# A change to a kernel

A Trainium2 kernel in Tile. Each change is traced through the code before it is run; then its result is given, and at the end why.

## The inputs

From the reference program:

~~~python
kernel_name = 'mk_conv_preact_d4_conv_nchw64_d9e0af'
~~~

The reference program's inputs, by name, type and shape:

~~~text
x: float32 [16, 64, 128, 128]
L0_conv_conv_w: float32 [64, 64]
L2_conv_W: float32 [64, 64, 3, 3]
L2_conv_b: float32 [64]
L3_conv_w_bin: float32 [64, 64, 3, 3]
L3_conv_w1x1: float32 [64, 64, 1, 1]
L3_conv_b1x1: float32 [64]
L3_conv_gamma: float32 [64]
L3_conv_beta: float32 [64]
~~~

## The kernel

This version passes the check below.

~~~python
from contextlib import ExitStack
import numpy as np
import concourse.bass as bass
import concourse.tile as tile
from concourse import mybir
from concourse._compat import with_exitstack
F32 = mybir.dt.float32
AF = mybir.ActivationFunctionType
ALU = mybir.AluOpType
AX = mybir.AxisListType
B, C, H, W = 16, 64, 128, 128
P = 128
HW = H * W
HH = H // 2
NP = H // 2
R = 8
NS = HH // R
EARLY = 3
CP = 4
GN_EPS = 1e-5
BN_EPS = 1e-5
TO_SLOTS = [(0, 0, 1, 0), (0, 1, 0, 0), (0, 1, 1, 1), (1, 0, 0, 1), (1, 0, 1, 2), (1, 1, 0, 2)]
TO_PAIRS = [(0, 0, 0, 1), (0, 0, 1, 0), (0, 1, 0, 0), (1, 0, 1, 2), (1, 1, 0, 2), (1, 1, 1, 1)]
PLANE = NP * W
def single(table, n):
    for o in range(2):
        planes = [i for m, i, half, _ in table if (m, half) == (n, o)]
        if len(planes) == 1:
            return o, planes[0]
NAMES = [("I", P), ("same", P), ("hsame", P), ("gavg", P), ("gmean", P), ("bnavg", P), ("Id", C), ("q", 1),
         ("keep0", 1), ("keep1", 1), ("left", 1), ("right", 1), ("I3", 3 * P), ("lower", 1), ("upper", 1)]
AT = {}
K_END = 0
for _n, _w in NAMES:
    AT[_n] = (K_END, K_END + _w)
    K_END += _w
class InOrder:
    def __init__(self, tc, engine):
        self.tc, self.engine = tc, engine
    def __getattr__(self, name):
        call = getattr(self.engine, name)
        def ordered(*args, **kwargs):
            return self.tc.keep_in_program_order(call(*args, **kwargs))
        return ordered
def constants():
    k = np.zeros((P, K_END), np.float32)
    p = np.arange(P)
    ch = p % C
    def put(name, a):
        k[:, AT[name][0]:AT[name][1]] = a
    same = ch[:, None] == ch[None, :]
    pair = ch[:, None] // 2 == ch[None, :] // 2
    put("I", np.eye(P))
    put("same", same)
    put("hsame", 0.5 * same)
    put("gavg", 0.25 * pair)
    put("gmean", pair / (2.0 * HW))
    put("bnavg", (ch[:, None] == (p // 2)[None, :]) / (B * HW))
    put("Id", ch[:, None] == np.arange(C)[None, :])
    put("q", 0.25)
    put("keep0", (~((ch >= C // 4) & (ch < C // 2)))[:, None])
    put("keep1", (~(ch < C // 4))[:, None])
    left, right = ch < C // 4, (ch >= C // 4) & (ch < C // 2)
    put("left", left[:, None])
    put("right", right[:, None])
    put("I3", np.concatenate([np.eye(P) * m[:, None] for m in (left, ~left & ~right, right)], axis=1))
    put("lower", (p < C)[:, None])
    put("upper", (p >= C)[:, None])
    return k
@with_exitstack
def tile_kernel(ctx: ExitStack, tc: tile.TileContext, x, cw_h, w2_t, b2, wbin_t, w1_t, b1, gamma, beta, consts, out):
    nc = tc.nc
    pe, dve, act, sp, pool = (InOrder(tc, e) for e in (nc.tensor, nc.vector, nc.scalar, nc.sync, nc.gpsimd))
    PSUM = bass.MemoryType.PSUM
    cpool = ctx.enter_context(tc.tile_pool(name="cpool", bufs=1))
    dram = ctx.enter_context(tc.tile_pool(name="dram", bufs=1, space=bass.MemoryType.DRAM))
    small = ctx.enter_context(tc.tile_pool(name="small", bufs=4))
    kc = cpool.tile([P, K_END], F32, name="kc")
    nc.sync.dma_start(kc, consts)
    def k(name):
        return kc[:, AT[name][0]:AT[name][1]]
    def load_const(src, shape, name):
        t = cpool.tile(shape, F32, name=name)
        nc.sync.dma_start(t, src)
        return t
    cwh = load_const(cw_h, [P, C], "cwh")
    b2_sb = load_const(b2, [P, 1], "b2_sb")
    b1_sb = load_const(b1, [P, 1], "b1_sb")
    gamma_sb = load_const(gamma, [P, 1], "gamma_sb")
    beta_sb = load_const(beta, [P, 1], "beta_sb")
    bn_sum = cpool.tile([P, B * NS], F32, name="bn_sum")
    bn_sq = cpool.tile([P, B * NS], F32, name="bn_sq")
    x2_d = [dram.tile([W + (2 * C + 1) * PLANE], F32, name=f"x2_d{b}") for b in range(B)]
    x3_d = [dram.tile([C * HW], F32, name=f"x3_d{b}") for b in range(B)]
    y_d = [dram.tile([C * HW], F32, name=f"y_d{b}") for b in range(B)]
    def flat(ap):
        return ap.rearrange("p j w -> p (j w)")
    def halves(d, h, r0, n):
        v = d[0:C * HW].rearrange("(c r) -> c r", r=HW)
        return v[:, (h * HH + r0) * W:(h * HH + r0 + n) * W]
    def pairs(d, s):
        return d.rearrange("(c j s w) -> c j s w", j=NP, s=2, w=W)[:, :, s, :]
    def planes(d, shift=0):
        return d[W + shift:W + shift + 2 * C * PLANE].rearrange("(p j w) -> p j w", j=NP, w=W)
    with ExitStack() as ph:
        wpool = ph.enter_context(tc.tile_pool(name="wpool", bufs=1))
        xin = ph.enter_context(tc.tile_pool(name="xin", bufs=2))
        work = ph.enter_context(tc.tile_pool(name="work", bufs=2))
        ring = ph.enter_context(tc.tile_pool(name="ring", bufs=2))
        stp = ph.enter_context(tc.tile_pool(name="stp", bufs=2))
        ps_two = ph.enter_context(tc.tile_pool(name="ps_two", bufs=2, space=PSUM))
        ps_one = ph.enter_context(tc.tile_pool(name="ps_one", bufs=1, space=PSUM))
        ps_po = ph.enter_context(tc.tile_pool(name="ps_po", bufs=1, space=PSUM))
        ps_g = ph.enter_context(tc.tile_pool(name="ps_g", bufs=1, space=PSUM))
        ps_sm = ph.enter_context(tc.tile_pool(name="ps_sm", bufs=1, space=PSUM))
        def sv(name, n=1):
            return small.tile([P, n], F32, tag=name, name=name)
        def cols(o):
            return slice(o * C, (o + 1) * C)
        last = [1]
        def small_product(dst, wt, src):
            for o in (1 - last[0], last[0]):
                pe.matmul(dst[cols(o)], wt[:, cols(o)], src, start=True, stop=True)
            last[0] = o
        bank = ps_sm.tile([P, 512], F32, name="bank")
        turn = [0]
        def sm(n, rows=P):
            if n > 8:
                return bank[0:rows, P:P + n]
            turn[0] = (turn[0] + 1) % 16
            return bank[0:rows, 8 * turn[0]:8 * turn[0] + n]
        xw = wpool.tile([P, W // 2, C + 1, 2], F32, name="xw")
        nc.gpsimd.memset(xw[:, :, C, :], 1.0)
        xh = wpool.tile([P, 3, R + 2, W + 2], F32, name="xh")
        nc.gpsimd.memset(xh, 0.0)
        junk = wpool.tile([P, R * W], mybir.dt.bfloat16, name="junk")
        wbd = wpool.tile([P, P], F32, name="wbd")
        nc.gpsimd.memset(wbd, 0.0)
        w2 = wpool.tile([P, 3, 3, P], F32, name="w2")
        w3 = wpool.tile([P, 3, 3, P], F32, name="w3")
        nc.gpsimd.memset(w2, 0.0)
        nc.gpsimd.memset(w3, 0.0)
        for slot, i, o, ky in TO_SLOTS:
            nc.scalar.dma_start(w2[i * C:(i + 1) * C, slot, :, o * C:(o + 1) * C], w2_t[:, ky])
        wm = wpool.tile([P, 3, P], F32, name="wm")
        for n in range(2):
            o = 1 - single(TO_SLOTS, n)[0]
            nc.vector.tensor_copy(wm[:, :, cols(o)], w2[:, n, :, cols(o)])
        w0 = wpool.tile([P, P], F32, name="w0")
        nc.gpsimd.memset(w0, 0.0)
        wb = work.tile([P, R + 1, W + 2], F32, tag="u", name="wb")
        wb = flat(wb)[0:C, 0:9 * C].rearrange("p (y x c) -> p y x c", y=3, x=3)
        w1 = work.tile([P, R, W + 2], F32, tag="e", name="w1", bufs=1)[0:C, 0, 0:C]
        nc.scalar.dma_start(wb, wbin_t)
        nc.scalar.dma_start(w1, w1_t)
        for ky in range(3):
            pw = sm(3 * C, rows=C).rearrange("p (k c) -> p k c", k=3)
            for kx in range(3):
                nc.tensor.matmul(pw[:, kx, :], wb[:, ky, kx, :], w1, start=True, stop=True)
            for slot, i, o, kk in TO_PAIRS:
                if kk == ky:
                    nc.vector.tensor_copy(w3[i * C:(i + 1) * C, slot, :, o * C:(o + 1) * C], pw)
        packed = {}
        for name, w, table in (("pk2", w2, TO_SLOTS), ("pk3", w3, TO_PAIRS)):
            nc.vector.tensor_add(w[:, 2], w[:, 0], w[:, 1])
            packed[name] = wpool.tile([P, 2, C], F32, name=name)
            for n in range(2):
                o, i = single(table, n)
                for kx, half in ((1, i), (0, 1 - i)):
                    nc.vector.tensor_copy(
                        packed[name][half * C:(half + 1) * C, n], w[i * C:(i + 1) * C, n, kx, o * C:(o + 1) * C]
                    )
        diffs, twins = {}, {}
        for name in ("d2", "d3"):
            diffs[name] = wpool.tile([P, 2, CP, W + 2], F32, name=name)
            nc.gpsimd.memset(diffs[name], 0.0)
            twins[name] = wpool.tile([P, 2, CP, W + 2], F32, name=f"q{name}")
            nc.gpsimd.memset(twins[name], 0.0)
        chains = []
        def tick():
            for c in list(chains):
                if next(c, chains) is chains:
                    chains.remove(c)
        def rstd(mE, eps):
            me = sv("me", 2)
            dve.tensor_copy(me, mE)
            nv = sv("nv")
            dve.scalar_tensor_tensor(nv, me[:, 0:1], me[:, 0:1], me[:, 1:2], op0=ALU.mult, op1=ALU.subtract)
            var = sv("var")
            dve.tensor_scalar(var, nv, -1.0, eps, op0=ALU.mult, op1=ALU.add)
            sd = sv("sd")
            act.activation(sd, var, AF.Sqrt)
            yield
            r0 = sv("r0")
            dve.reciprocal(r0, sd)
            e = sv("e")
            dve.scalar_tensor_tensor(e, var, r0, r0, op0=ALU.mult, op1=ALU.mult)
            dve.tensor_scalar(e, e, -0.5, 1.5, op0=ALU.mult, op1=ALU.add)
            r = sv("r")
            dve.tensor_mul(r, r0, e)
            return r, me[:, 0:1]
        def coefficients(st, put, back=None):
            s2 = sv("s2", 2)
            dve.tensor_reduce(s2, st, axis=AX.X, op=ALU.add)
            yield
            pm = sm(2)
            small_product(pm, k("gmean"), s2)
            yield
            r, mean = yield from rstd(pm, GN_EPS)
            co = sv("co", 2) if back is None else sv("co2", 6)
            dve.tensor_copy(co[:, 0:1], r)
            dve.scalar_tensor_tensor(co[:, 1:2], mean, -1.0, r, op0=ALU.mult, op1=ALU.mult)
            if back is not None:
                dve.reciprocal(co[:, 2:3], r)
                dve.tensor_mul(co[:, 3:4], co[:, 2:3], k("left"))
                dve.tensor_mul(co[:, 4:5], co[:, 2:3], k("right"))
                dve.tensor_add(co[:, 5:6], mean, back)
            put(co)
        lead = {}
        def gram_chain(b, pg):
            gs = stp.tile([P, C + 1], F32, tag="gs", name=f"gs_{b}", bufs=1)
            dve.tensor_copy(gs, pg)
            if b > 1:
                yield
            gd = sm(C + 1)
            small_product(gd, k("same"), gs)
            yield
            g = stp.tile([P, C + 1], F32, tag="g", name=f"g_{b}", bufs=1)
            dve.tensor_scalar_mul(g, gd, 1.0 / HW)
            mu = g[:, C:C + 1]
            st = sv("st0", 2)
            dve.tensor_copy(st[:, 0:1], mu)
            junk0 = stp.tile([P, C], F32, tag="junk0", name=f"junk0_{b}", bufs=1)
            dve.scalar_tensor_tensor(
                junk0, g[:, 0:C], 1.0, k("Id"), op0=ALU.mult, op1=ALU.mult, accum_out=st[:, 1:2]
            )
            if b > 1:
                yield
            pm = sm(2)
            small_product(pm, k("gavg"), st)
            yield
            r, mean = yield from rstd(pm, GN_EPS)
            vv = sv("vv", 5)
            dve.tensor_scalar_mul(vv[:, 0:1], mu, -1.0)
            dve.tensor_sub(vv[:, 1:2], mu, mean)
            dve.tensor_copy(vv[:, 2:3], mu)
            dve.tensor_sub(vv[:, 3:4], mu, mean)
            dve.tensor_scalar_mul(vv[:, 4:5], mean, -1.0)
            if b > 1:
                yield
            pr = sm(2 * P, rows=2)
            pe.matmul(pr[:, 0:P], vv[:, 0:2], k("hsame"), start=True, stop=True)
            pe.matmul(pr[:, P:2 * P], vv[:, 2:4], k("hsame"), start=True, stop=True)
            yield
            rw = stp.tile([2, 2 * P], F32, tag="rw", name=f"rw_{b}", bufs=1)
            dve.tensor_copy(rw, pr)
            if b > 1:
                yield
            pc = sm(C)
            pe.matmul(pc, rw[:, 0:P], rw[:, P:P + C], start=True, stop=True)
            yield
            cs = stp.tile([P, 2, C], F32, tag="cs", name=f"cs_{b}", bufs=1)
            for s in range(2):
                dve.tensor_add(cs[:, s, :], pc, g[:, 0:C])
            rc = stp.tile([P, C], F32, tag="rc", name=f"rc_{b}", bufs=1)
            dve.tensor_scalar(rc, cwh, r, 0.5, op0=ALU.mult, op1=ALU.mult)
            csf = cs.rearrange("p s c -> p (s c)")
            if b > 1:
                yield
            pq = sm(C)
            small_product(pq, csf, rc)
            yield
            r2 = sv("r2")
            dve.tensor_mul(r2, r, r)
            for s in range(2):
                rows = slice(s * C, (s + 1) * C)
                dve.tensor_scalar_mul(wbd[rows, rows], pq[rows], r2[rows])
            ad = stp.tile([P, C], F32, tag="ad", name=f"ad_{b}", bufs=1)
            dve.scalar_tensor_tensor(ad, pq, r2, k("Id"), op0=ALU.mult, op1=ALU.add)
            abd = stp.tile([P, P], F32, tag="abd", name=f"abd_{b}", bufs=EARLY + 3)
            dve.tensor_add(abd, wbd, k("I"))
            if b > 1:
                yield
            pd = sm(C + 3)
            small_product(pd[:, 0:C], csf, ad)
            small_product(pd[:, C:C + 2], abd, vv[:, 2:4])
            small_product(pd[:, C + 2:C + 3], wbd, vv[:, 4:5])
            yield
            pp = stp.tile([P, 2, C], F32, tag="pp", name=f"pp_{b}", bufs=1)
            for s in range(2):
                dve.tensor_mul(pp[:, s, :], pd[:, 0:C], ad)
            av = sv("av", 3)
            dve.tensor_copy(av, pd[:, C:C + 3])
            if b > 1:
                yield
            pk = sm(1)
            small_product(pk, pp.rearrange("p s c -> p (s c)"), k("q"))
            yield
            bias = sv("bias")
            dve.tensor_copy(bias, av[:, 2:3])
            st1 = sv("st1", 2)
            dve.tensor_add(st1[:, 0:1], av[:, 0:1], bias)
            t = sv("t1")
            dve.scalar_tensor_tensor(t, av[:, 1:2], av[:, 1:2], pk, op0=ALU.mult, op1=ALU.subtract)
            dve.scalar_tensor_tensor(
                st1[:, 1:2], st1[:, 0:1], st1[:, 0:1], t, op0=ALU.mult, op1=ALU.subtract
            )
            if b > 1:
                yield
            pm = sm(2)
            small_product(pm, k("gavg"), st1)
            yield
            r, mean = yield from rstd(pm, GN_EPS)
            co = stp.tile([P, 4], F32, tag="co1", name=f"co1_{b}", bufs=EARLY + 3)
            dve.tensor_copy(co[:, 0:1], r)
            dve.tensor_sub(co[:, 1:2], bias, mean)
            dve.tensor_mul(co[:, 1:2], co[:, 1:2], r)
            dve.reciprocal(co[:, 2:3], r)
            dve.tensor_copy(co[:, 3:4], mean)
            lead[b] = abd, co
        class Gram:
            first, last = 0, NS + 1
            def __init__(self, b):
                self.b, self.xr, self.w = b, {}, 0
            def at(self, i, q):
                b = self.b
                CG = C // 8
                if i < NS:
                    if q == 0 and i != 1:
                        for m in range(i + (1 if i == 2 else 2) if i else 0, min(i + 3, NS)):
                            t = xin.tile([P, CG, W], F32, tag="xr", name=f"xr_{b}_{m}", bufs=3)
                            sp.dma_start(t, x[b].rearrange("c h w -> h c w")[:, m * CG:(m + 1) * CG, :])
                            self.xr[m] = t
                    if q == 3 and i > 0:
                        for m in (0, 1) if i == 1 else (i,):
                            act.copy(
                                xw[:, :, m * CG:(m + 1) * CG, :].rearrange("p w c t -> p c w t"),
                                self.xr.pop(m).rearrange("p c (w t) -> p c w t", t=2),
                            )
                    return
                n = 4 * (i - NS) + q
                if n == 0:
                    self.pg = ps_g.tile([P, CP, W], F32, tag="g", name=f"pg_{b}")[:, 0, 0:C + 1]
                for _ in range(22 if n < 4 else 20 if n < 6 else 0):
                    w = self.w
                    s = w % 2
                    pe.matmul(
                        self.pg[s * C:(s + 1) * C, :], xw[:, w // 2, 0:C, s], xw[:, w // 2, :, s],
                        start=(w < 2), stop=(w >= W - 2),
                    )
                    last[0] = s
                    self.w += 1
                if n == 6:
                    chains.append(gram_chain(b, self.pg))
        lo, hi = slice(0, C), slice(C, P)
        coefs2, coefs3 = {}, {}
        class Front:
            first, last = -3, NS
            def __init__(self, b):
                self.b, self.xs, self.po, self.x2 = b, {}, {}, {}
                self.st = stp.tile([P, 2, NS], F32, tag="st2", name=f"st2_{b}")
            def chunk(self, i):
                return xh[:, (self.b * NS + i) % 3]
            def normalized(self, dst, src, rows=slice(0, P)):
                act.activation(dst, src, AF.Identity, bias=self.co[rows, 1:2], scale=self.co[rows, 0:1])
            def load(self, i):
                b = self.b
                t = xin.tile([P, R, W], F32, tag="x", name=f"x_{b}_{i}")
                for h in range(2):
                    sp.dma_start(flat(t[h * C:(h + 1) * C]), halves(x[b].rearrange("c h w -> (c h w)"), h, i * R, R))
                self.xs[i] = t
            def mix(self, i, g):
                po = ps_po.tile([P, CP, W], F32, tag="po", name=f"po_{self.b}_{i}_{g}")
                small_product(po, self.abd, self.xs[i][:, g * CP:(g + 1) * CP, :])
                self.po[i, g] = po
            def prepare(self, i, g):
                po = self.po[i, g]
                self.normalized(self.chunk(i)[:, 1 + g * CP:1 + (g + 1) * CP, 1:1 + W], po)
                if g == 0 and i > 0:
                    self.normalized(self.chunk(i - 1)[:, R + 1, 1:1 + W], po[:, 0, :])
                if g == 1 and i + 1 < NS:
                    self.normalized(self.chunk(i + 1)[:, 0, 1:1 + W], po[:, CP - 1, :])
            def at(self, i, q):
                b = self.b
                if q == 0:
                    if i == -3:
                        self.xe = xin.tile([P, W], F32, tag="xe", name=f"xe_{b}", bufs=1)
                        sp.dma_start(self.xe[lo], x[b][:, HH, :])
                        sp.dma_start(self.xe[hi], x[b][:, HH - 1, :])
                        sp.dma_start(x2_d[b][0:W].rearrange("(p w) -> p w", p=1), w0[0:1, 0:W])
                    if i + 3 < NS:
                        self.load(i + 3)
                    if -1 <= i < NS - 1:
                        self.prepare(i + 1, 1)
                    if 1 <= i:
                        self.store(i - 1)
                        act.activation(
                            junk.rearrange("p (j w) -> p j w", w=W), self.x2.pop(i - 1), AF.Square,
                            accum_out=self.st[:, 1, i - 1:i],
                        )
                    if i == NS:
                        chains.append(coefficients(self.st, lambda co: coefs2.update({b: co}), b2_sb))
                if q == 1 and -2 <= i < NS - 2:
                    if i == -2:
                        self.abd, self.co = lead.pop(b)
                        self.pe = ps_g.tile([P, CP, W], F32, tag="g", name=f"pe_{b}")[:, 0, :]
                        small_product(self.pe, self.abd, self.xe)
                    self.mix(i + 2, 0)
                if q == 2:
                    if i == -2:
                        nc.gpsimd.memset(self.chunk(0)[lo, 0, :], 0.0)
                        self.normalized(self.chunk(0)[hi, 0, 1:1 + W], self.pe[hi], hi)
                        self.pel = small.tile([P, W], F32, tag="pel", name=f"pel_{b}", bufs=1)
                        self.normalized(self.pel[lo], self.pe[lo], lo)
                    if i == NS - 2:
                        nc.gpsimd.memset(self.chunk(NS - 1)[hi, R + 1, :], 0.0)
                        act.copy(self.chunk(NS - 1)[lo, R + 1, 1:1 + W], self.pel[lo])
                if 0 <= i < NS:
                    self.sobel(i, q)
                if q == 2 and -2 <= i < NS - 2:
                    self.prepare(i + 2, 0)
                if q == 3 and -2 <= i < NS - 2:
                    self.mix(i + 2, 1)
                    self.xs.pop(i + 2)
            def sobel(self, i, q):
                b = self.b
                v = self.chunk(i)
                if q == 0:
                    self.u = work.tile([P, R + 1, W + 2], F32, tag="u", name=f"u_{b}_{i}")
                    self.e = work.tile([P, R, W + 2], F32, tag="e", name=f"e_{b}_{i}", bufs=1)
                    dve.scalar_tensor_tensor(
                        self.u, v[:, 1:R + 2, :], 3.0, v[:, 0:R + 1, :], op0=ALU.mult, op1=ALU.add
                    )
                    dve.tensor_sub(self.e, v[:, 2:R + 2, :], v[:, 0:R, :])
                h, p = self.u[:, 0:R, :], self.e[:, :, 0:W + 1]
                gx, gy = h[:, :, 0:W], p[:, :, 0:W]
                if q == 1:
                    dve.scalar_tensor_tensor(h, h, 3.0, self.u[:, 1:R + 1, :], op0=ALU.mult, op1=ALU.add)
                    dve.scalar_tensor_tensor(p, self.e[:, :, 1:W + 2], 3.0, p, op0=ALU.mult, op1=ALU.add)
                    dve.tensor_sub(gx, h[:, :, 2:W + 2], gx)
                    dve.scalar_tensor_tensor(gy, gy, 3.0, p[:, :, 1:W + 1], op0=ALU.mult, op1=ALU.add)
                if q == "before 2":
                    act.activation(gx, gx, AF.Abs)
                    act.activation(gy, gy, AF.Abs)
                if q == 2:
                    dve.scalar_tensor_tensor(
                        gx, v[:, 1:1 + R, 1:1 + W], self.co[:, 2:3], gx, op0=ALU.mult, op1=ALU.add
                    )
                if q == 3:
                    dve.scalar_tensor_tensor(
                        gx, gy, self.co[:, 3:4], gx, op0=ALU.add, op1=ALU.add, accum_out=self.st[:, 0, i:i + 1]
                    )
                    self.x2[i] = gx
            def store(self, i):
                d = planes(x2_d[self.b]).rearrange("(c s) j w -> c s j w", s=2)
                for h in range(2):
                    for s in range(2):
                        j0 = (h * HH + i * R) // 2
                        sp.dma_start(
                            d[:, s, j0:j0 + R // 2, :],
                            self.x2[i][h * C:(h + 1) * C].rearrange("p (j s) w -> p s j w", s=2)[:, s],
                        )
        def by_parity(t):
            v = t[:, 0:R, :].rearrange("p (j s) w -> p s j w", s=2)
            return v[:, 0], v[:, 1]
        def difference(name, n, t, m=CP):
            even, odd = by_parity(t)
            after = t[:, 1:R + 1, :].rearrange("p (j s) w -> p s j w", s=2)[:, 1]
            dve.tensor_sub(diffs[name][:, n, 0:m, 1:1 + W], (after if n else even)[:, 0:m], odd[:, 0:m])
        def taps(o, p, wts, srcs, pad=0):
            made = []
            for kx in (1, 0, 2):
                o0, o1 = (0, W) if kx == 1 else (1, W) if kx == 0 else (0, W - 1)
                for wt, src in zip(wts, srcs):
                    made.append((
                        p[cols(o), :, o0:o1], wt[:, kx, cols(o)], src[:, :, o0 + kx - 1 + pad:o1 + kx - 1 + pad]
                    ))
            return made
        def issue(halves):
            n = [0, 0]
            while n[0] < len(halves[0]) or n[1] < len(halves[1]):
                o = 1 - last[0]
                if n[o] == len(halves[o]):
                    o = last[0]
                dst, wt, src = halves[o][n[o]]
                n[o] += 1
                pe.matmul(dst, wt, src, start=(n[o] == 1), stop=(n[o] == len(halves[o])))
                last[0] = o
        def products(p, wts, srcs):
            issue([taps(o, p, wts, srcs) for o in range(2)])
        def shared(p, wt, t, m=CP):
            products(p[:, 0:m], [wt], [by_parity(t)[1][:, 0:m]])
        def own(p, n, table, wt, name, m=CP, both=None):
            d, q, pk = diffs[name][:, n, 0:m], twins[name][:, n, 0:m], packed[f"pk{name[1]}"][:, n]
            o, _ = single(table, n)
            some = [None, None]
            some[1 - o] = taps(1 - o, p[:, 0:m], [wt[:, n] if both is None else both], [d], 1)
            some[o] = [
                (p[cols(o), 0:m], pk, q[:, :, 1:1 + W]),
                (p[cols(o), 0:m, 0:W - 1], wt[:, n, 2, cols(o)], d[:, :, 2:1 + W]),
            ]
            issue(some)
        tiles3 = {}
        class Layer2:
            first, last = -2, NS
            def __init__(self, b):
                self.b, self.v, self.whole, self.edges, self.p = b, {}, {}, {}, {}
                self.st = stp.tile([P, 2, NS], F32, tag="st3", name=f"st3_{b}")
                tiles3[b] = []
            def load(self, i):
                b = self.b
                N = (R + 1) * W + 2
                t = ring.tile([P, N], F32, tag="v2", name=f"v2_{b}_{i}", bufs=3)
                for c0, c1, shift in ((0, C // 4, 1), (C // 4, C // 2, -1), (C // 2, C, 0)):
                    cut = R * W + 1 - shift
                    parts = [(0, i * R, N)] if i + 1 < NS else [(0, i * R, cut), (cut, -R, N)]
                    for at, j, end in parts:
                        for s in range(2):
                            first = j * W + at - 1 + shift
                            src = x2_d[b][W + first:W + first + 2 * C * PLANE].rearrange("(c s n) -> s c n", s=2, n=PLANE)
                            sp.dma_start(t[s * C + c0:s * C + c1, at:end], src[s, c0:c1, 0:end - at])
                self.v[i] = t[:, 1:N - 1].rearrange("p (j w) -> p j w", w=W)
                self.whole[i] = t
            def store(self, i):
                d, t = x3_d[self.b], tiles3[self.b][i]
                for s in range(2):
                    v = pairs(d, 1)[:, i * R:(i + 1) * R, :].rearrange("c (n s) w -> c s n w", s=2)
                    sp.dma_start(v[:, s], t[hi, s])
                for s in range(2):
                    j = i * R + 1 + s
                    m = CP if i + 1 < NS or s == 0 else CP - 1
                    if j + 2 * m <= NP:
                        v = pairs(d, 0)[:, j:j + 2 * m, :].rearrange("c (n s) w -> c s n w", s=2)[:, 0]
                    else:
                        v = pairs(d, 0)[:, j - 1:j - 1 + 2 * m, :].rearrange("c (n s) w -> c s n w", s=2)[:, 1]
                    sp.dma_start(v, t[lo, s, 0:m])
                if i + 1 == NS:
                    sp.dma_start(pairs(d, 0)[:, 0:1, :], t[lo, 1, CP - 1:CP])
            def twin(self, n):
                d, q = diffs["d2"], twins["d2"]
                _, i = single(TO_SLOTS, n)
                pool.dma_start(flat(q[cols(i), n]), flat(d[cols(i), n]))
                pool.dma_start(
                    flat(q[cols(1 - i), n])[:, 1:CP * (W + 2)], flat(d[cols(i), n])[:, 0:CP * (W + 2) - 1]
                )
            def at(self, i, q):
                b = self.b
                closing = i + 1 == NS
                m = CP - 1 if closing else CP
                if q == 0:
                    if 1 <= i:
                        two = self.p.pop(i - 1)[0]
                        e = self.edges.pop(i - 1).rearrange("p t (m n) -> p t n m", n=2)
                        for side, w in ((0, 0), (1, W - 1)):
                            dve.tensor_add(two[:, :, :, w], two[:, :, :, w], e[:, side])
                        x3 = ring.tile([P, 2, CP, W], F32, tag="x3", name=f"x3_{b}_{i - 1}", bufs=NS + 2)
                        tiles3[b].append(x3)
                        dve.scalar_tensor_tensor(
                            x3.rearrange("p s j w -> p s (j w)"), two.rearrange("p s j w -> p s (j w)"), 1.0,
                            self.c.unsqueeze(1).to_broadcast([P, 2, CP * W]),
                            op0=ALU.mult, op1=ALU.add, accum_out=self.st[:, 0, i - 1:i],
                        )
                    if 0 <= i < NS:
                        difference("d2", 0, self.v[i], m)
                        self.twin(0)
                if q == 1:
                    if i == 0:
                        self.wi = stp.tile([P, 2, 3, P], F32, tag="wi", name=f"wi_{b}", bufs=1)
                        for n, base in ((0, w2[:, 2]), (1, wm)):
                            dve.scalar_tensor_tensor(
                                self.wi[:, n].rearrange("p k o -> p (k o)"), k("I3"), self.co[:, 2:3],
                                base.rearrange("p k o -> p (k o)"), op0=ALU.mult, op1=ALU.add,
                            )
                    if i + 2 < NS:
                        self.load(i + 2)
                    if 1 <= i:
                        act.activation(
                            junk, tiles3[b][i - 1].rearrange("p s j w -> p (s j w)"), AF.Square,
                            accum_out=self.st[:, 1, i - 1:i],
                        )
                    if i == NS:
                        chains.append(coefficients(self.st, lambda co: coefs3.update({b: co})))
                if q == 2:
                    if -1 <= i < NS - 1:
                        if i == -1:
                            self.co = coefs2.pop(b)
                        t, f = self.v[i + 1], self.whole.pop(i + 1)
                        act.activation(f, f, AF.Identity, bias=self.co[:, 1:2], scale=self.co[:, 0:1])
                        e = stp.tile([P, 2, R], F32, tag="edges", name=f"edges_{b}_{i + 1}", bufs=3)
                        for side, at in ((0, 0), (1, W + 1)):
                            for rows, j in ((lo, 1), (hi, 0)):
                                n = at + j * W
                                pool.tensor_scalar_mul(
                                    e[rows, side], f[rows, n:n + (R - 1) * W + 1:W], self.co[rows, 3 + side:4 + side]
                                )
                        self.edges[i + 1] = e
                        pool.tensor_scalar_mul(t[:, :, 0], t[:, :, 0], k("keep0"))
                        pool.tensor_scalar_mul(t[:, :, W - 1], t[:, :, W - 1], k("keep1"))
                    if 0 <= i < NS:
                        t = self.v[i]
                        one = ps_one.tile([P, CP, W], F32, tag="one", name=f"one2_{b}_{i}")
                        two = ps_two.tile([P, 2, CP, W], F32, tag="two", name=f"two2_{b}_{i}")
                        self.p[i] = two, one
                        shared(one, self.wi[:, 0], t, m)
                        if closing:
                            small_product(one[:, m, :], w0, t[:, R, :])
                        both = self.wi[:, 1]
                        own(two[:, 1], 1, TO_SLOTS, w2, "d2", m, both)
                        if closing:
                            p = two[:, 1, m:CP]
                            issue([taps(0, p, [both], [t[:, R:R + 1, :]]), taps(1, p, [both], [t[:, R - 1:R, :]])])
                    if 1 <= i:
                        self.store(i - 1)
                if q == 3:
                    if 0 <= i < NS:
                        t = self.v.pop(i)
                        two, one = self.p[i]
                        both = self.wi[:, 1]
                        own(two[:, 0], 0, TO_SLOTS, w2, "d2", m, both)
                        if closing:
                            p, srcs = two[:, 0, m:CP], [t[:, R - 2:R - 1, :], t[:, R - 1:R, :]]
                            issue([taps(0, p, [w2[:, 0], both], srcs), taps(1, p, [both, w2[:, 1]], srcs)])
                        self.c = ring.tile([P, CP * W], F32, tag="c2", name=f"c2_{b}_{i}", bufs=1)
                        act.activation(self.c, flat(one), AF.Identity, bias=self.co[:, 5:6])
                if q == "after 3" and -1 <= i < NS - 1:
                    difference("d2", 1, self.v[i + 1], CP if i + 2 < NS else CP - 1)
                    self.twin(1)
        class Layer3:
            first, last = -1, NS
            def __init__(self, b):
                self.b, self.v, self.p, self.y = b, {}, {}, {}
            def prepare(self, i):
                b, tiles = self.b, tiles3[self.b]
                t = ring.tile([P, R + 1, W], F32, tag="v3", name=f"v3_{b}_{i}")
                self.v[i] = t
                def norm(dst, src, co):
                    act.activation(dst, src, AF.Identity, bias=co[:, 1:2], scale=co[:, 0:1])
                if i == 0:
                    self.co = coefs3.pop(b)
                    self.edge = {}
                    for half in ("lower", "upper"):
                        self.edge[half] = sv(f"edge_{half}", 2)
                        dve.tensor_scalar_mul(self.edge[half], self.co, k(half))
                    norm(t[:, 0, :], tiles[NS - 1][:, 1, CP - 1, :], self.edge["lower"])
                else:
                    norm(t[:, 0, :], tiles[i - 1][:, 1, CP - 1, :], self.co)
                v = t[:, 1:R + 1, :].rearrange("p (n s) w -> p s n w", s=2)
                norm(v[:, 0], tiles[i][:, 0], self.co)
                m = CP if i + 1 < NS else CP - 1
                norm(v[:, 1, 0:m], tiles[i][:, 1, 0:m], self.co)
                if m < CP:
                    norm(t[:, R, :], tiles[i][:, 1, m, :], self.edge["upper"])
            def twin(self, n):
                d, q = diffs["d3"], twins["d3"]
                _, i = single(TO_PAIRS, n)
                act.copy(q[cols(i), n, :, 1:1 + W], d[cols(i), n, :, 1:1 + W])
                act.copy(q[cols(1 - i), n, :, 2:2 + W], d[cols(i), n, :, 1:1 + W])
            def at(self, i, q):
                b = self.b
                n = b * NS + i
                if q == 0 and 0 <= i < NS:
                    self.twin(1)
                    t = self.v[i]
                    one = ps_one.tile([P, CP, W], F32, tag="one", name=f"one3_{b}_{i}")
                    two = ps_two.tile([P, 2, CP, W], F32, tag="two", name=f"two3_{b}_{i}")
                    self.p[i] = two, one
                    shared(one, w3[:, 2], t)
                    own(two[:, 0], 0, TO_PAIRS, w3, "d3")
                if q == 1:
                    if 0 <= i < NS:
                        two, one = self.p[i]
                        own(two[:, 1], 1, TO_PAIRS, w3, "d3")
                        self.v.pop(i)
                        self.c = ring.tile([P, CP * W], F32, tag="c3", name=f"c3_{b}_{i}", bufs=1)
                        act.activation(self.c, flat(one), AF.Identity, bias=b1_sb)
                    if i + 1 < NS:
                        self.prepare(i + 1)
                    if 1 <= i:
                        y = self.y.pop(i - 1)
                        for s in range(2):
                            for z in range(2):
                                v = pairs(y_d[b], s)[:, (i - 1) * R:i * R, :].rearrange("c (n z) w -> c z n w", z=2)
                                sp.dma_start(v[:, z], y[s * C:(s + 1) * C, z])
                if q == 2:
                    if 0 <= i < NS:
                        y = ring.tile([P, 2, CP, W], F32, tag="y", name=f"y_{b}_{i}")
                        self.y[i] = y
                        two = self.p.pop(i)[0].rearrange("p s j w -> p s (j w)")
                        dve.scalar_tensor_tensor(
                            y.rearrange("p s j w -> p s (j w)"), two, 1.0,
                            self.c.unsqueeze(1).to_broadcast([P, 2, CP * W]),
                            op0=ALU.mult, op1=ALU.add, accum_out=bn_sum[:, n:n + 1],
                        )
                    if i + 1 < NS:
                        difference("d3", 0, self.v[i + 1])
                if q == 3:
                    if i + 1 < NS:
                        self.twin(0)
                        difference("d3", 1, self.v[i + 1])
                    if 0 <= i < NS:
                        act.activation(
                            junk, self.y[i].rearrange("p s j w -> p (s j w)"), AF.Square,
                            accum_out=bn_sq[:, n:n + 1],
                        )
        starts = ((Layer3, 35), (Layer2, 25), (Front, 15))
        live = {}
        def run(stage, b, i, q):
            if 0 <= b < B and stage.first <= i <= stage.last:
                if (stage, b) not in live:
                    live[stage, b] = stage(b)
                live[stage, b].at(i, q)
        pace = {}
        at = 0
        for b in range(B):
            half = 1 <= b <= 2 * EARLY
            pace[b] = at, 2 if half else 1
            at += (NS // 2 if half else NS) + {0: 4, 2 * EARLY: 2}.get(b, 0)
        for step in range(8 * (B - 1) + 35 + NS + 1):
            for q in range(4):
                if q == 2:
                    for b in range(B):
                        i = step - starts[2][1] - NS * b
                        if 0 <= i < NS:
                            live[Front, b].sobel(i, "before 2")
                for stage, at in starts:
                    for b in range(B):
                        run(stage, b, step - at - NS * b, q)
                if q == 3:
                    for b in range(B):
                        run(Layer2, b, step - starts[1][1] - NS * b, "after 3")
                for b in range(B):
                    at, n = pace[b]
                    for m in range(n):
                        v = 4 * n * (step - at) + n * q + m
                        run(Gram, b, v // 4, v % 4)
                tick()
        while chains:
            tick()
    ps_sm = ctx.enter_context(tc.tile_pool(name="ps_bn", bufs=1, space=PSUM))
    mv = cpool.tile([P, 2], F32, name="mv")
    dve.tensor_reduce(mv[:, 0:1], bn_sum, axis=AX.X, op=ALU.add)
    dve.tensor_reduce(mv[:, 1:2], bn_sq, axis=AX.X, op=ALU.add)
    pm = ps_sm.tile([P, 2], F32, name="pm_bn")
    pe.matmul(pm, k("bnavg"), mv, start=True, stop=True)
    me = cpool.tile([P, 2], F32, name="me_bn")
    dve.tensor_copy(me, pm)
    var = cpool.tile([P, 1], F32, name="var_bn")
    dve.scalar_tensor_tensor(var, me[:, 0:1], me[:, 0:1], me[:, 1:2], op0=ALU.mult, op1=ALU.subtract)
    dve.tensor_scalar(var, var, -1.0, BN_EPS, op0=ALU.mult, op1=ALU.add)
    sd = cpool.tile([P, 1], F32, name="sd_bn")
    act.activation(sd, var, AF.Sqrt)
    r0 = cpool.tile([P, 1], F32, name="r0_bn")
    dve.reciprocal(r0, sd)
    e = cpool.tile([P, 1], F32, name="e_bn")
    dve.scalar_tensor_tensor(e, var, r0, r0, op0=ALU.mult, op1=ALU.mult)
    dve.tensor_scalar(e, e, -0.5, 1.5, op0=ALU.mult, op1=ALU.add)
    sc = cpool.tile([P, 1], F32, name="sc")
    dve.tensor_mul(sc, r0, e)
    dve.tensor_mul(sc, sc, gamma_sb)
    sh = cpool.tile([P, 1], F32, name="sh")
    dve.tensor_mul(sh, me[:, 0:1], sc)
    dve.tensor_sub(sh, beta_sb, sh)
    io = ctx.enter_context(tc.tile_pool(name="io", bufs=6))
    N = 16 * W
    NQ = HH * W // N
    parts = [(b, q) for b in range(B) for q in range(NQ)]
    loaded = {}
    def whole(d, q):
        return d.rearrange("(p n) -> p n", p=P)[:, q * N:(q + 1) * N]
    def fetch(n):
        if n < len(parts):
            b, q = parts[n]
            yt = io.tile([P, N], F32, tag="yt", name=f"yt_{b}_{q}")
            sp.dma_start(yt, whole(y_d[b], q))
            rt = io.tile([P, N], F32, tag="rt", name=f"rt_{b}_{q}")
            sp.dma_start(rt, whole(x3_d[b], q))
            loaded[n] = yt, rt
    for n in range(4):
        fetch(n)
    for n, (b, q) in enumerate(parts):
        fetch(n + 4)
        yt, rt = loaded.pop(n)
        act.activation(yt, yt, AF.Relu, bias=sh, scale=sc)
        dve.scalar_tensor_tensor(rt, yt, 255.0, rt, op0=ALU.min, op1=ALU.add)
        sp.dma_start(whole(out[b].rearrange("c h w -> (c h w)"), q), rt)
def kernel(x, L0_conv_conv_w, L2_conv_W, L2_conv_b, L3_conv_w_bin, L3_conv_w1x1, L3_conv_b1x1, L3_conv_gamma,
           L3_conv_beta):
    import concourse.bacc as bacc
    from concourse.bass_utils import run_bass_kernel_spmd
    def laid(a):
        return np.ascontiguousarray(a)
    def both(a):
        return laid(np.tile(np.asarray(a).reshape(C, -1), (2, 1)))
    def twice(a):
        return laid(np.repeat(np.asarray(a).reshape(C, -1), 2, axis=0))
    given = {
        "x": laid(x),
        "cw_h": both(np.asarray(L0_conv_conv_w).T),
        "w2_t": laid(np.asarray(L2_conv_W).transpose(1, 2, 3, 0)),
        "b2": both(L2_conv_b),
        "wbin_t": laid(np.asarray(L3_conv_w_bin).transpose(0, 2, 3, 1)),
        "w1_t": laid(np.asarray(L3_conv_w1x1).reshape(C, C).T),
        "b1": both(L3_conv_b1x1),
        "gamma": twice(L3_conv_gamma),
        "beta": twice(L3_conv_beta),
        "consts": constants(),
    }
    nc = bacc.Bacc("TRN2", target_bir_lowering=False, num_devices=1)
    args = {
        n: nc.dram_tensor(f"in_{n}", a.shape, mybir.dt.from_np(a.dtype), kind="ExternalInput").ap()
        for n, a in given.items()
    }
    out = nc.dram_tensor("out_0", (B, C, H, W), F32, kind="ExternalOutput").ap()
    with tile.TileContext(nc) as tc:
        tile_kernel(tc, **args, out=out)
    res = run_bass_kernel_spmd(nc, [{f"in_{n}": a for n, a in given.items()}], core_ids=[0])
    return res.results[0]["out_0"]
~~~

## The check

Each version is built for the chip and then run in the instruction-level simulator with its race detector on. The run must end, and the outputs must be finite and agree with the reference within bounds. A version can fail by a data race, a semaphore race, a deadlock, NaN or inf, wrong values, a read of memory that it has not written, or a refusal by the build. The simulator fills memory that was never written with NaN and refuses most reads of bytes that still belong to an earlier tile. Tile gives a tile its slot at its first write; tiles of one tag take their slots in the order in which the code first writes them, while other ready work may be reordered; a deadlock over slots is found when the kernel is built.

## Change 1, to the kernel above

~~~diff
--- before.py
+++ after.py
@@ -425,7 +425,7 @@
             def sobel(self, i, q):
                 b = self.b
                 v = self.chunk(i)
-                if q == 0:
+                if q == "first of 0":
                     self.u = work.tile([P, R + 1, W + 2], F32, tag="u", name=f"u_{b}_{i}")
                     self.e = work.tile([P, R, W + 2], F32, tag="e", name=f"e_{b}_{i}", bufs=1)
                     dve.scalar_tensor_tensor(
@@ -439,7 +439,7 @@
                     dve.scalar_tensor_tensor(p, self.e[:, :, 1:W + 2], 3.0, p, op0=ALU.mult, op1=ALU.add)
                     dve.tensor_sub(gx, h[:, :, 2:W + 2], gx)
                     dve.scalar_tensor_tensor(gy, gy, 3.0, p[:, :, 1:W + 1], op0=ALU.mult, op1=ALU.add)
-                if q == "before 2":
+                if q == "first of 2":
                     act.activation(gx, gx, AF.Abs)
                     act.activation(gy, gy, AF.Abs)
                 if q == 2:
@@ -543,6 +543,11 @@
                 pool.dma_start(
                     flat(q[cols(1 - i), n])[:, 1:CP * (W + 2)], flat(d[cols(i), n])[:, 0:CP * (W + 2) - 1]
                 )
+            def square(self, i):
+                act.activation(
+                    junk, tiles3[self.b][i].rearrange("p s j w -> p (s j w)"), AF.Square,
+                    accum_out=self.st[:, 1, i:i + 1],
+                )
             def at(self, i, q):
                 b = self.b
                 closing = i + 1 == NS
@@ -571,16 +576,6 @@
                                 self.wi[:, n].rearrange("p k o -> p (k o)"), k("I3"), self.co[:, 2:3],
                                 base.rearrange("p k o -> p (k o)"), op0=ALU.mult, op1=ALU.add,
                             )
-                    if i + 2 < NS:
-                        self.load(i + 2)
-                    if 1 <= i:
-                        act.activation(
-                            junk, tiles3[b][i - 1].rearrange("p s j w -> p (s j w)"), AF.Square,
-                            accum_out=self.st[:, 1, i - 1:i],
-                        )
-                    if i == NS:
-                        chains.append(coefficients(self.st, lambda co: coefs3.update({b: co})))
-                if q == 2:
                     if -1 <= i < NS - 1:
                         if i == -1:
                             self.co = coefs2.pop(b)
@@ -596,6 +591,12 @@
                         self.edges[i + 1] = e
                         pool.tensor_scalar_mul(t[:, :, 0], t[:, :, 0], k("keep0"))
                         pool.tensor_scalar_mul(t[:, :, W - 1], t[:, :, W - 1], k("keep1"))
+                    if i + 2 < NS:
+                        self.load(i + 2)
+                    if i == NS:
+                        self.square(i - 1)
+                        chains.append(coefficients(self.st, lambda co: coefs3.update({b: co})))
+                if q == 2:
                     if 0 <= i < NS:
                         t = self.v[i]
                         one = ps_one.tile([P, CP, W], F32, tag="one", name=f"one2_{b}_{i}")
@@ -609,6 +610,8 @@
                         if closing:
                             p = two[:, 1, m:CP]
                             issue([taps(0, p, [both], [t[:, R:R + 1, :]]), taps(1, p, [both], [t[:, R - 1:R, :]])])
+                    if 1 <= i < NS:
+                        self.square(i - 1)
                     if 1 <= i:
                         self.store(i - 1)
                 if q == 3:
@@ -620,9 +623,10 @@
                         if closing:
                             p, srcs = two[:, 0, m:CP], [t[:, R - 2:R - 1, :], t[:, R - 1:R, :]]
                             issue([taps(0, p, [w2[:, 0], both], srcs), taps(1, p, [both, w2[:, 1]], srcs)])
-                        self.c = ring.tile([P, CP * W], F32, tag="c2", name=f"c2_{b}_{i}", bufs=1)
-                        act.activation(self.c, flat(one), AF.Identity, bias=self.co[:, 5:6])
-                if q == "after 3" and -1 <= i < NS - 1:
+                if q == "first of 3" and 0 <= i < NS:
+                    self.c = ring.tile([P, CP * W], F32, tag="c2", name=f"c2_{b}_{i}", bufs=1)
+                    act.activation(self.c, flat(self.p[i][1]), AF.Identity, bias=self.co[:, 5:6])
+                if q == "last of 3" and -1 <= i < NS - 1:
                     difference("d2", 1, self.v[i + 1], CP if i + 2 < NS else CP - 1)
                     self.twin(1)
         class Layer3:
@@ -717,17 +721,18 @@
             at += (NS // 2 if half else NS) + {0: 4, 2 * EARLY: 2}.get(b, 0)
         for step in range(8 * (B - 1) + 35 + NS + 1):
             for q in range(4):
-                if q == 2:
-                    for b in range(B):
-                        i = step - starts[2][1] - NS * b
-                        if 0 <= i < NS:
-                            live[Front, b].sobel(i, "before 2")
+                for b in range(B):
+                    i = step - starts[2][1] - NS * b
+                    if 0 <= i < NS and q in (0, 2):
+                        live[Front, b].sobel(i, f"first of {q}")
+                    if q == 3:
+                        run(Layer2, b, step - starts[1][1] - NS * b, "first of 3")
                 for stage, at in starts:
                     for b in range(B):
                         run(stage, b, step - at - NS * b, q)
                 if q == 3:
                     for b in range(B):
-                        run(Layer2, b, step - starts[1][1] - NS * b, "after 3")
+                        run(Layer2, b, step - starts[1][1] - NS * b, "last of 3")
                 for b in range(B):
                     at, n = pace[b]
                     for m in range(n):
~~~

### Trace

1. The diff, hunk by hunk.
- `sobel`: the block writing `self.u` (tag `u`, 2 slots) and `self.e` (tag `e`, 1 slot) answers to `"first of 0"`; the Abs block answers to `"first of 2"`.
- `Layer2.square(i)`: a method holding the Square into `junk` and `st[:, 1, i]`.
- `Layer2.at`, q 1: Square and load leave their old place. Normalization of `v[i+1]`, the `edges` tile (3 slots) and the keep masks move from q 2 to q 1. `load(i + 2)` (tag `v2`, 3 slots) follows them. At `i == NS`, `square(NS-1)` precedes the chain.
- q 2: `square(i - 1)` for 1 <= i < NS, after the matmuls and before `store`.
- q 3: the copy of PSUM `one` into `c2` (1 slot) moves to `"first of 3"`; `"after 3"` becomes `"last of 3"`.
- Driver loop: calls `first of 0`, `first of 2` and `first of 3` ahead of the stages.

2. Names. The driver forms `f"first of {q}"` for q in (0, 2), giving exactly the two strings that `sobel` tests. `"first of 3"` and `"last of 3"` go through `run` into `Layer2.at`, which tests both. The integer call `self.sobel(i, 0)` from `Front.at` now only forms views of `self.u` and `self.e`, set earlier in the same quarter. `live[Front, b]` is indexed only for 0 <= i < 8, and Front b is created at i = -3, three steps earlier. No key or attribute is missing.

3. Does `first of 0` read rows of `chunk(i)` not yet written? It reads rows 0 to 9.
- Rows 1..4: `prepare(i, 0)` at q 2 of step i-2.
- Rows 5..8: `prepare(i, 1)` at q 0 of step i-1.
- Row 9: `prepare(i+1, 0)`, at q 2 of step i-1.
- Row 0: `prepare(i-1, 1)`, at q 0 of step i-2.

For i = 0, row 0 comes from the memset and the `hi` normalization at i = -2, q 2. For i = 7, row 9 comes from the memset and `act.copy` at i = 6, q 2. What the block now precedes is `prepare(i+1, 1)`, which writes `chunk(i+1)` and row 0 of `chunk(i+2)`. With modulus 3 these are other buffers than `chunk(i)`. Every row has its writer in an earlier quarter.

4. Does the early write of `u_i` overtake the store of `x2[i-1]`, which lives in `u_{i-1}`? With 2 slots, `u_i` takes the slot of `u_{i-2}`. Its last readers are `store(i-2)` and the Square at q 0 of step i-1, all issued a step before.
- First trips: `wb` holds the first slot, `u_0` the second, and `u_1` takes that of `wb`, whose readers are in the setup.
- Middle: `u_4` takes the slot of `u_2`, stored at i = 3.
- Batch seam: b at i = 8 shares a step with b+1 at i = 0. `u_{b+1,0}` takes the slot of `u_{b,6}`, stored at i = 7, while `x2[7]` sits in the other slot and is stored later in that quarter.

`e_i` takes the one slot of `e_{i-1}`, last read at q 3 of the step before. No slot request precedes the code of a reader that it waits for.

5. Is `coefs2` ready for `coefs2.pop(b)` now at q 1 instead of q 2? Front b appends its chain at i = 8, step 23 + 8b, q 0. Layer2 at i = -1 is step 24 + 8b.
- Tick at 23 q0: `tensor_reduce`, yield.
- Tick at 23 q1: `small_product`, yield.
- Tick at 23 q2: `rstd` as far as Sqrt, yield.
- Tick at 23 q3: the rest and `put(co)`.

The pop at 24 q1 follows with the tick at 24 q0 to spare. `co2` has its 6 columns filled before `put`, so the bias, the scale and columns 3 and 4 for the edges are written. `wi` at i = 0 uses a `self.co` set a step before.

6. Does normalization at q 1 find `v[i+1]` loaded and not yet read? At i = -1 it takes `v[0]`, loaded at i = -2. At i = 2 it takes `v[3]`, loaded at i = 1. At i = 6 it takes `v[7]`, loaded at i = 5. No code reads `v[i+1]` between the load and q 1; its first `difference` is at `last of 3` of step i. The edge products still stand after the activation and before the two masks, so they read unmasked values.

On Pool the neighbours are the `twin(0)` DMAs issued at q 0, which depend on a DVE difference of `v[i]`, not on this normalization. The Trainium skill's GPSIMD page warns that cores can read stale bytes another core wrote in the preceding instruction; here each product and mask reads and writes the same partitions, and Tile generates its dependencies.

7. `load(i + 2)` after the normalization: with 3 slots, `v2_{i+2}` takes the slot of `v2_{i-1}`, last read by `own`, or by the closing taps, at q 3 of step i-1. At the seam, b+1 at i = -2 coincides with b at i = 6, and its `load(0)` takes the slot of `v_{b,5}`, finished at i = 5, q 3. The DRAM source is complete in the code: `store(7)` is at step 23 + 8b, q 0, and `load(0)` at q 1.

The `edges` tile written at step i is number i+1; number i-1 was read at q 0 and number i is alive. Three slots hold them.

8. The Square move. At 1 <= i < 8, `tiles3[b][i-1]` was appended at q 0, so q 2 finds it. At i = 8, `square(7)` runs at q 1 before the append of the chain. All eight columns of `st[:, 1]` precede the reduction: 0..6 at q 2 of steps 1..7, 7 at q 1 of step 8. `coefs3` is put by the fourth tick, 34 + 8b q0, and Layer3 pops it at 34 + 8b, q 1. `junk` is written by ACT alone, kept in program order.

9. Does `c2` read a finished `one`? At q 2, `shared` completes both halves with `stop`, over m = 4 rows, or 3 in the closing trip, where `small_product(one[:, m, :], ...)` fills row 3. Nothing adds to `one` at q 3. So `first of 3` sees all 512 columns, and `self.p[i]` lasts until q 0 of i+1.

The PE work of `Layer2` at q 3 goes to `two`, a separate tile; the Trainium skill's PSUM page makes same-bank, same-quadrant access by two engines at the same time an error, and the tiles have different banks. `c2_{i-1}` was read at q 0 of step i, before the sole slot is asked for again. `one3` follows at the next q 0, after this read.

10. Deadlock across engines: each moved instruction has its producers and its slot's former readers earlier in the code, as steps 3 to 9 list, so engine order and data order agree and form no cycle. The matmul sequence and `last` are untouched. Tile shapes and slot counts are the same, so space does not grow, and no operand changes engine or memory.

11. Weighing: the riskiest accesses are the earlier `coefs2.pop(b)`, closed by `put(co)` in the tick at 23 + 8b q3, and the early read of `chunk(i)` row 9, closed by `prepare(i + 1, 0)` at q 2 of the previous step. No fault stands, so a pass is the forecast; the remaining doubt is how the scheduler treats `keep_in_program_order`, whose body is not printed.

Verdict before the run: it passes the check (chance of passing: 93 in 100).

### Result

The version passed the check. It also gave the right result on a Trainium2 chip.

## Why change 1 passed

A near version read memory that it had not written, or went out of bounds:

~~~text
RuntimeError: Attempt to read data for sbuf tensor st3_0_1217 (id: 172) accessed memory that's partially uninitialized
~~~

From that version to this one:

~~~diff
--- before.py
+++ after.py
@@ -544,4 +544,9 @@
                     flat(q[cols(1 - i), n])[:, 1:CP * (W + 2)], flat(d[cols(i), n])[:, 0:CP * (W + 2) - 1]
                 )
+            def square(self, i):
+                act.activation(
+                    junk, tiles3[self.b][i].rearrange("p s j w -> p (s j w)"), AF.Square,
+                    accum_out=self.st[:, 1, i:i + 1],
+                )
             def at(self, i, q):
                 b = self.b
@@ -590,4 +595,5 @@
                         self.load(i + 2)
                     if i == NS:
+                        self.square(i - 1)
                         chains.append(coefficients(self.st, lambda co: coefs3.update({b: co})))
                 if q == 2:
@@ -605,9 +611,6 @@
                             p = two[:, 1, m:CP]
                             issue([taps(0, p, [both], [t[:, R:R + 1, :]]), taps(1, p, [both], [t[:, R - 1:R, :]])])
-                    if 1 <= i:
-                        act.activation(
-                            junk, tiles3[b][i - 1].rearrange("p s j w -> p (s j w)"), AF.Square,
-                            accum_out=self.st[:, 1, i - 1:i],
-                        )
+                    if 1 <= i < NS:
+                        self.square(i - 1)
                     if 1 <= i:
                         self.store(i - 1)
~~~

It could most easily have broken in the statistics of `Layer2`. At `i == NS`, q 1, the code appends `coefficients(self.st, ...)`, and the `tick()` ending that quarter runs `dve.tensor_reduce(s2, st, ...)` over all eight columns of both rows. Column 7 of the Square row must therefore have its writer earlier in the code. `self.square(i - 1)`, one line above the append, supplies it. Columns 0 to 6 come from `self.square(i - 1)` at q 2 of i = 1 to 7.

The near version kept the whole Square under `if 1 <= i` at q 2, so column 7 was written at i = 8, q 2, a quarter after the reduction had been issued. Its message names `st3_0_1217`, partially uninitialized: the `st3` tile of batch 0. It does not name the instruction; the reader is likely that `tensor_reduce`, as only column 7 was still missing at that point.

The deciding rule comes from the code and the message: in unrolled code like this, a dependency that Tile generates by itself makes a read wait for a write only if that write is traced before it, and the simulator refuses most reads of unwritten bytes, this one among them. In the kernel before the change, the Square stood directly above the append in q 1, which protected it.

The trace in hindsight. Step 7 names a wrong reader: `own` reads `diffs`, `twins` and `packed`, not the `v2` tile, so outside the closing trip the last reader of `v2_{i-1}` is `shared` at q 2 of step i-1; that is earlier than the step says, and its conclusion stands. Step 8 decided it: `square(7)` at q 1 stands before the append, and columns 0 to 6 are written at steps 1 to 7. Its tick count recounts: ticks at 33 + 8b q1, q2, q3 and 34 + 8b q0, with the pop at 34 + 8b q1. Step 11 did not list this access among the riskiest, though the near version broke there.

Step 6 closes Pool partly on "reads and writes the same partitions". That alone is not enough: partition 64 falls to core 0 in the `hi` product and to core 4 in the full mask, so Tile's dependencies must order them. Step 11 left the body of `keep_in_program_order` open; the passing runs show no harm from it here.

To carry over. When an accumulating write is moved to a later quarter, check its last trip against the append of the chain that reduces the tile: the final column must be written in the code before the tick that issues the reduction.
